# A change to a kernel

A Trainium2 kernel in raw Bass. Each change is traced through the code before it is run; then its result is given, and at the end why.

## The inputs

From the reference program:

~~~python
kernel_name = 'mk_adj_seq_d1_adj_r2_26f61b'
~~~

The reference program's inputs, by name, type and shape:

~~~text
x: float32 [4096, 256]
adj: int32 [4096, 4096]
L0_gnn_Wq: float32 [256, 256]
L0_gnn_bq: float32 [256]
L0_gnn_Wk: float32 [256, 256]
L0_gnn_bk: float32 [256]
L0_gnn_Wv: float32 [256, 256]
L0_gnn_bv: float32 [256]
L0_gnn_Wo: float32 [256, 256]
L0_gnn_bo: float32 [256]
L0_gnn_W1: float32 [1024, 256]
L0_gnn_b1: float32 [1024]
L0_gnn_W2: float32 [256, 1024]
L0_gnn_b2: float32 [256]
L0_gnn_ln1_g: float32 [256]
L0_gnn_ln1_b: float32 [256]
L0_gnn_ln2_g: float32 [256]
L0_gnn_ln2_b: float32 [256]
~~~

## The kernel

This version passes the check below. Parts that the changes do not touch are left out, as marked.

~~~python
from contextlib import ExitStack
import concourse.bass as bass
from concourse import mybir
# ... lines 4 to 10 stand in the diff
P = 128
N = 4096
D = 256
HEADS = 8
DK = D // HEADS
FF = 1024
EPS = 1e-5
TILES = N // P
GROUP = 4
GROUPS = TILES // GROUP
KC = D // P
FC = FF // P
SCALE = 1.0 / float(DK) ** 0.5
NEG = -1.0e9
MISSING = -1.0e30
BANK = 512
BANKS = 8
FOUND = 8
# ... lines 29 to 45 stand in the diff
class At:
    def __init__(self, g, j, g0):
        self.g = g + j // GROUP if j >= GROUP else g
        self.j = j % GROUP
        self.g0 = g0 + j // GROUP
        self.rep = GROUP * self.g0 + self.j
        self.par = self.rep % 2
# ... lines 53 to 66 left out
    def next(self):
        return At(self.g, self.j + 1, self.g0)
def build(nc, x, xT, adj, wqkvT, bq, bk, bqkv, woT, bo, w1T, b1, w2T, b2, g1, be1, g2, be2, out):
    with ExitStack() as ctx:
        def sb(name, shape, dt=F32):
            return ctx.enter_context(nc.sbuf_tensor(name, shape, dt))
        def sem(name):
            return ctx.enter_context(nc.semaphore(name))
        def flat(ap):
            return ap.rearrange("p a b -> p (a b)")
        ps = ctx.enter_context(nc.psum_tensor("ps", [P, BANKS, BANK], F32))
        QE, SMALL, ELL, POST, ME, ACC = 0, 2, 3, 4, 6, 7
        wqkv = sb("wqkv", [P, KC, 3 * D])
        wo = sb("wo", [P, KC, D])
        w1 = sb("w1", [P, KC, FF])
        w2 = sb("w2", [P, FC, D])
        bias_qkv = sb("bias_qkv", [P, 3 * D])
# ... lines 84 to 86 left out
        rows = {n: sb("row_" + n, [P, D]) for n in ("bo", "b2", "g1", "be1", "g2", "be2")}
        ident = sb("ident", [P, P])
        not_ident = sb("not_ident", [P, P])
        before = sb("before", [P, P])
# ... lines 91 to 99 left out
        q_all = sb("q_all", [P, TILES, D])
        kv_dram = nc.dram_tensor("kv_table", (N, 2 * D), F32, kind="Internal").ap()
        kv_self = [sb(f"kv_self{i}", [P, 2 * D]) for i in range(2)]
# ... lines 103 to 113 left out
        MOST = [max(NCH[i::2]) for i in range(2)]
# ... lines 115 to 117 left out
        spread = sb("spread", [P, REST * FOUND * HEADS])
        slot_hot = [sb(f"slot_hot{i}", [P, MOST[i] * (16 if i == 0 else 8)]) for i in range(2)]
        slot_of = [sb(f"slot_of{i}", [P, MOST[i]]) for i in range(2)]
# ... lines 121 to 134 stand in the diff
        recip = sb("recip", [P, HEADS])
        flag = sb("flag", [P, 1], I32)
        flag_f = sb("flag_f", [P, 1])
# ... lines 138 to 145 stand in the diff
        s_kv_out = [sem("s_kv_out0"), sem("s_kv_out1")]
        adj_loaded = [sem("adj_loaded0"), sem("adj_loaded1")]
        diag_clear = sem("diag_clear")
# ... lines 149 to 166 left out
        product_ready = sem("product_ready")
# ... lines 168 to 175 left out
        top_all_ready = sem("top_all_ready")
        me_ps = sem("me_ps")
        below_ready = sem("below_ready")
        probs_ready = sem("probs_ready")
        weighted = sem("weighted")
        acc_ps = sem("acc_ps")
# ... lines 182 to 196 left out
        post = {"g": GROUP, **views, **post_signals("p_")}
        ff_flat = flat(post_buffers["ffT"][:])
        xbuf = ff_flat[:, 0:2 * KC * GROUP * P].rearrange("p (b k n) -> p b k n", b=2, k=KC)
        words = NCH[0] * ROOM[0] * HEADS
        spread_of = [ff_flat[:, 0:words], spread[:]]
        rt_of = [ff_flat[:, words:words + NCH[0] * P].rearrange("p (c n) -> p c n", n=P), rt[0][:], rt[1][:]]
        lots = words + NCH[0] * P
        picked_of = [ff_flat[:, lots:lots + NCH[0] * ROOM[0]], picked[:]]
        absent_of = [ff_flat[:, lots + NCH[0] * ROOM[0]:lots + 2 * NCH[0] * ROOM[0]], absent[:]]
# ... lines 206 to 217 stand in the diff
        gstat = sb("gstat", [P, 4])
        gpost = {"g": 1, **{n: (v[:, 0:1] if n in ("ctx", "x", "h1", "stats", "mv", "rstd") else v) for n, v in views.items()},
                 **post_signals("g_")}
        gpost["ctxT"] = post_buffers["ctxT"][:, :, 0:P]
        gpost["ffT"] = post_buffers["ffT"][:, :, 0:P]
        (s_gx, s_gkt_ps, s_gkt, s_gadj, s_gmask, s_gdiag, s_gxq, s_gqt_ps, s_gqt, s_gscores, s_gmasked, s_gmax, s_gnm,
# ... lines 224 to 230 stand in the diff
        x_rows = x.rearrange("(t p) d -> p t d", p=P)
        out_rows = out.rearrange("(t p) d -> p t d", p=P)
        xT_cols = xT.rearrange("(k p) n -> p k n", p=P)
        def wait(eng, s, value):
            if not isinstance(value, int) or value > 0:
                eng.wait_ge(s, value)
        def unit_range(q):
            return q.total(U_AT)
        def per_unit(table, q, u):
            at = unit_range(q) + u
            return table[:, bass.ds(at, 1)] if not isinstance(at, int) else table[:, at:at + 1]
        def lists(q, u):
            if q.rep == 0:
# ... lines 244 to 249 stand in the diff
            a = adj_buf[q.par]
            cols = EDGES[q.rep]
            dve.wait_ge(adj_loaded[q.par], (q.g * 2 + q.j // 2 + 1) * 16)
            diag = a[:, bass.ds(q.t * P, P)] if not isinstance(q.t, int) else a[:, q.t * P:(q.t + 1) * P]
            wait(dve, extracted, q.t)
            nc.vector.tensor_tensor(diag, diag, not_ident[:], ALU.mult).then_inc(diag_clear, 1)
# ... lines 256 to 284 left out
        def count_act(act, q):
            act.wait_ge(diag_clear, q.t + 1)
            wait(act, counted, q.t)
            for u in range(q.nseg):
                lo, hi = EDGES[q.rep][u], EDGES[q.rep][u + 1]
                last = nc.scalar.activation(counted_out[:, lo:hi], adj_buf[q.par][:, lo:hi], ACT.Copy,
                                            accum_out=per_unit(counts, q, u))
            last.then_inc(counted, 1)
# ... lines 293 to 337 left out
        def distance_act(act, q):
            wait(act, me_ps, q.t - 1)
            if q.rep == 0:
                act.wait_ge(s_qkv_ps, TILES)
            act.wait_ge(starts_ready, q.g + 1)
            for u in range(q.nseg):
                w = q.per * P
                last = nc.scalar.activation(flat(rt_of[buf(q)])[:, u * w:(u + 1) * w], edge_no[:, 0:w], ACT.Abs,
                                            bias=per_unit(neg_mid, q, u))
            last.then_inc(distance, 1)
        def rt_dve(dve, q):
            dve.wait_ge(distance, q.t + 1)
            for u in range(q.nseg):
                w = q.per * P
                part = flat(rt_of[buf(q)])[:, u * w:(u + 1) * w]
                last = nc.vector.tensor_scalar(part, part, per_unit(half, q, u), None, ALU.is_le)
            last.then_inc(rt_ready, 1)
        def lists_pe(pe, q, prefixes):
            pe.wait_ge(rt_ready, q.t + 1)
            pe.wait_ge(starts_ready, prefixes)
            wait(pe, onehot_ready, q.t)
            w = q.room + 2
            for c in range(q.nch):
                last = nc.tensor.matmul(ps[:, SMALL, c * w:(c + 1) * w], rt_of[buf(q)][:, c, :], lists(q, c // q.per),
                                        start=True, stop=True)
            last.then_inc(lists_ps, 1)
        def hot(q):
            return slot_hot[q.par][:, 0:q.nch * q.room].rearrange("p (c k) -> p c k", k=q.room)
        def cols_dve(dve, q):
# ... lines 367 to 370 left out
            nc.vector.tensor_tensor(slots.rearrange("p (u c) -> p u c", c=q.per),
                                    edge_col[:, 0:q.per].unsqueeze(1).to_broadcast([P, q.nseg, q.per]),
                                    at[:, :, q.room].rearrange("p (u c) -> p u c", c=q.per), ALU.subtract).then_inc(slots_ready, 1)
            nc.vector.tensor_copy(row_of[q.par][:, 0:q.nch], at[:, :, q.room + 1])
            dve.wait_ge(slots_ready, q.t + 1)
            nc.vector.tensor_tensor(hot(q), slot_no[:, 0:q.room].unsqueeze(1).to_broadcast([P, q.nch, q.room]),
                                    slots.unsqueeze(2).to_broadcast([P, q.nch, q.room]), ALU.is_equal).then_inc(hot_ready, 1)
            dve.wait_ge(hot_ready, q.t + 1)
            wait(dve, cols_ready, q.t)
# ... lines 380 to 398 stand in the diff
            wait(act, acc_ps, q.t - 1)
            rows_at = bass.ds(q.t * P, P) if not isinstance(q.t, int) else slice(q.t * P, (q.t + 1) * P)
            act.dma_start(kv_self[q.par][:], kv_dram[rows_at, :]).then_inc(self_loaded[q.par], 16)
        def q_tile(q):
            return q_all[:, bass.ds(q.t, 1), :] if not isinstance(q.t, int) else q_all[:, q.t:q.t + 1, :]
        def fills(q):
# ... lines 405 to 411 stand in the diff
                    last = nc.tensor.matmul(ps[:, bank, c * D:(c + 1) * D], rt_of[buf(q)][:, c0 + c, :], flat(q_tile(q)),
                                            start=True, stop=True)
                last.then_inc(qe_ps, 1)
        def scores_dve(dve, q):
            dve.wait_ge(gathered[q.par], (q.total(G_AT) + q.nch) * 16)
            for bank, c0, n, place, number in fills(q):
# ... lines 418 to 442 stand in the diff
            pe.wait_ge(onehot_ready, q.t + 1)
            w = q.room * HEADS
            for u in range(q.nseg):
                for c in range(q.per):
                    k = u * q.per + c
                    bank, off = ELL + u * w // BANK, u * w % BANK
                    last = nc.tensor.matmul(ps[:, bank, off:off + w], onehot_of[buf(q)][:, k, :],
                                            spread_of[1 if q.rep else 0][:, k * w:(k + 1) * w], start=(c == 0), stop=(c == q.per - 1))
            last.then_inc(ell_ps, 1)
        def top_dve(dve, q):
            wait(dve, ell_masked, q.t)
            for u in range(q.nseg):
                last = nc.vector.tensor_scalar(absent_of[1 if q.rep else 0][:, u * q.room:(u + 1) * q.room], slot_no[:, 0:q.room], per_unit(counts, q, u), MISSING,
                                               ALU.is_ge, ALU.mult)
            last.then_inc(absent_ready, 1)
            dve.wait_ge(absent_ready, q.t + 1)
            dve.wait_ge(ell_ps, q.t + 1)
            k = q.nseg * q.room
            masked = spread_of[1 if q.rep else 0][:, 0:k * HEADS]
            src = flat(ps[:, ELL:ELL + (k * HEADS + BANK - 1) // BANK, :])[:, 0:k * HEADS]
            nc.vector.tensor_tensor(masked.rearrange("p (k h) -> p k h", h=HEADS), src.rearrange("p (k h) -> p k h", h=HEADS),
                                    absent_of[1 if q.rep else 0][:, 0:k].unsqueeze(2).to_broadcast([P, k, HEADS]), ALU.add).then_inc(ell_masked, 1)
# ... lines 465 to 488 stand in the diff
            last.then_inc(weighted, 1)
        def sum_pe(pe, q):
            pe.wait_ge(weighted, q.t + 1)
# ... lines 492 to 498 stand in the diff
            wait(dve, ctx_ready, q.t)
            nc.vector.reciprocal(recip[:], ps[:, ACC, 0:HEADS]).then_inc(recip_ready, 1)
            dve.wait_ge(recip_ready, q.t + 1)
            if q.j == 0:
                wait(dve, post["ctxT_ps"], q.g)
            nc.vector.tensor_tensor(post["ctx"][:, q.j, :].rearrange("p (h d) -> p h d", d=DK),
                                    ps[:, ACC, HEADS:HEADS + D].rearrange("p (h d) -> p h d", d=DK),
                                    recip[:].unsqueeze(2).to_broadcast([P, HEADS, DK]), ALU.mult).then_inc(ctx_ready, 1)
# ... lines 507 to 509 left out
        def post_store(sp, q, n, t):
            sp.wait_ge(q["final"], n + 1)
# ... lines 512 to 519 left out
        def post_pe_ctx(pe, q, n, bank, ctx_sem, ctx_value):
            pe.wait_ge(ctx_sem, ctx_value)
            wait(pe, q["res2"], n)
            transposed(pe, q["ctx"], q["g"], bank, q["ctxT_ps"])
        def post_pe_attn(pe, q, n, bank):
            pe.wait_ge(q["ctxT_done"], n + 1)
# ... lines 526 to 530 left out
        def post_pe_h1(pe, q, n, bank):
            pe.wait_ge(q["h1_done"], n + 1)
            transposed(pe, q["h1"], q["g"], bank, q["h1T_ps"])
        def post_pe_ff(pe, q, n, bank, fs):
            for f in fs:
                if f == 0:
                    pe.wait_ge(q["h1T"], n + 1)
                if f >= 2:
                    pe.wait_ge(q["ff"], n * FC + f - 1)
                for k in range(KC):
                    last = nc.tensor.matmul(ps[:, bank + f % 2, 0:q["g"] * P], w1[:, k, f * P:(f + 1) * P], q["ctxT"][:, k, :],
                                            start=(k == 0), stop=(k == KC - 1))
                last.then_inc(q["ff_ps"], 1)
        def post_pe_out(pe, q, n, bank, js):
            for j in js:
                if j == 0:
                    pe.wait_ge(q["ff"], (n + 1) * FC)
                for f in range(FC):
                    last = nc.tensor.matmul(ps[:, bank + j * D // BANK, j * D % BANK:j * D % BANK + D],
                                            q["ffT"][:, f, j * P:(j + 1) * P], w2[:, f, :], start=(f == 0), stop=(f == FC - 1))
                if j == q["g"] - 1:
                    last.then_inc(q["out_ps"], 1)
        def post_act_copy(act, q, n, bank, ready, done):
            w = KC * q["g"] * P
            act.wait_ge(q[ready], n + 1)
            src = flat(ps[:, bank:bank + (w + BANK - 1) // BANK, :])[:, 0:w]
            nc.scalar.copy(q["ctxT"], src.rearrange("p (k n) -> p k n", k=KC)).then_inc(q[done], 1)
        def post_act_ff(act, q, n, bank, fs):
            for f in fs:
                act.wait_ge(q["ff_ps"], n * FC + f + 1)
                nc.scalar.activation(q["ffT"][:, f, :], ps[:, bank + f % 2, 0:q["g"] * P], ACT.Relu,
                                     bias=bias_1T[:, f:f + 1]).then_inc(q["ff"], 1)
        def post_dve_sum(dve, q, n, bank, k):
            g = q["g"]
            w = g * D
            src = flat(ps[:, bank:bank + (w + BANK - 1) // BANK, :])[:, 0:w]
            ps_ready, other, add, res, mv_done = ((q["attn_ps"], q["x_biased"], q["x"], q["res1"], q["mv1"]) if k == 0 else
# ... lines 568 to 700 left out
        def general_dve(dve):
            with dve.Fori(0, TILES) as t:
                dve.wait_ge(s_gadj, (t + 1) * 16)
                nc.vector.tensor_tensor(gadj[:, bass.ds(t * P, P)], gadj[:, bass.ds(t * P, P)], ident[:], ALU.add).then_inc(s_gdiag, 1)
                dve.wait_ge(s_gdiag, t + 1)
                nc.vector.tensor_scalar(gmask, gadj, 0.0, NEG, ALU.is_equal, ALU.mult).then_inc(s_gmask, 1)
                dve.wait_ge(s_gmask, t + 1)
                for h in range(HEADS):
                    n = t * HEADS + h
                    dve.wait_ge(s_gscores, n + 1)
                    nc.vector.tensor_tensor(gS, flat(ps[:]), gmask, ALU.add).then_inc(s_gmasked, 1)
                    dve.wait_ge(s_gmasked, n + 1)
                    nc.vector.tensor_reduce(gstat[:, 0:1], gS, AX_X, ALU.max).then_inc(s_gmax, 1)
                    dve.wait_ge(s_gmax, n + 1)
                    nc.vector.tensor_scalar(gstat[:, 1:2], gstat[:, 0:1], -SCALE, None, ALU.mult).then_inc(s_gnm, 1)
# ... lines 716 to 719 left out
                    nc.vector.tensor_scalar(gpost["ctx"][:, 0, h * DK:(h + 1) * DK], ps[:, BANKS - 1, 0:DK], gstat[:, 3:4], None,
                                            ALU.mult).then_inc(s_gctx, 1)
# ... lines 722 to 725 left out
        def general(eng, path):
            eng.wait_ge(flag_ready, 1)
            eng.wait_ge(post["stored"], GROUPS * 16)
            raised = eng.value_load(flag[0:1, 0:1], min_val=0, max_val=1)
            with eng.If(raised > 0):
# ... lines 731 to 740 stand in the diff
        block = ctx.enter_context(nc.Block())
        @block.sync
        def _(sp):
            def load_adj(q):
                wait(sp, extracted, q.t - 1)
# ... lines 746 to 763 stand in the diff
            general(sp, general_sync)
        @block.gpsimd
        def _(pool):
            for t, v in ((ident, 0.0), (neg_half, -0.5), (eps_col, EPS), (not_ident, 1.0), (before, 1.0), (all_ones, 1.0),
                         (ones8, 1)):
                nc.gpsimd.memset(t[:], v).then_inc(s_const, 1)
            for b in adj_buf:
                nc.gpsimd.memset(b[:, N:N + FOUND], 1).then_inc(s_const, 1)
            pool.wait_ge(s_const, 9)
            diagonal = [[-1, P]]
            nc.gpsimd.affine_select(out=ident[:], in_=ident[:], compare_op=ALU.not_equal, fill=1.0, base=0,
                                    pattern=diagonal, channel_multiplier=1).then_inc(s_const, 1)
            nc.gpsimd.affine_select(out=not_ident[:], in_=not_ident[:], compare_op=ALU.not_equal, fill=0.0, base=0,
                                    pattern=diagonal, channel_multiplier=1).then_inc(s_const, 1)
            nc.gpsimd.affine_select(out=before[:], in_=before[:], compare_op=ALU.is_gt, fill=0.0, base=0,
                                    pattern=[[1, P]], channel_multiplier=-1).then_inc(s_const, 1)
            exact = {"allow_small_or_imprecise_dtypes": True}
            nc.gpsimd.iota(row_1[:], [[1, P]], base=1, channel_multiplier=0, **exact).then_inc(s_const, 1)
            nc.gpsimd.iota(edge_no[:], [[1, 3 * P]], base=0, channel_multiplier=0, **exact).then_inc(s_const, 1)
            nc.gpsimd.iota(edge_col[:], [[P, 3]], base=0, channel_multiplier=1, **exact).then_inc(s_const, 1)
            nc.gpsimd.iota(slot_no[:], [[1, max(ROOM)]], base=0, channel_multiplier=0, **exact).then_inc(s_const, 1)
            nc.gpsimd.iota(first_idx[:, :, ROOM[0] + 1], [[0, NSEG[0]]], base=1, channel_multiplier=1, **exact).then_inc(s_const, 1)
            nc.gpsimd.iota(idx_all[:, :, FOUND + 1], [[0, UNITS - NSEG[0]]], base=1, channel_multiplier=1, **exact).then_inc(s_const, 1)
            u = 0
            while u < UNITS:
                t = [i for i in range(TILES) if U_AT[i] <= u < U_AT[i + 1]][0]
                end = t
                while end < TILES and CHUNKS[end] == CHUNKS[t]:
# ... lines 792 to 820 stand in the diff
                    if j == 0 and g0 > 0:
                        post_pool_bias(pool, post, n)
                    if j == 1 and g0 > 0:
                        post_pool_affine(pool, post, n, 0)
                    if j == 2 and g0 > 0:
                        post_pool_b2(pool, post, n)
# ... lines 827 to 834 left out
                post_pool_affine(pool, post, n, 1)
                post_store(pool, post, n, n * GROUP)
# ... lines 837 to 844 stand in the diff
            for name, src in (("bo", bo), ("b2", b2), ("g1", g1), ("be1", be1), ("g2", g2), ("be2", be2)):
                act.dma_start(rows[name][:], src.to_broadcast([P, D])).then_inc(s_weights, 16)
            def take(t, par, i):
                act.wait_ge(s_qkv_ps, t + 1)
                wait(act, s_kv_out[par], i * 16)
# ... lines 850 to 864 stand in the diff
            distance_act(act, At(0, 0, 0))
            distance_act(act, At(0, 1, 0))
            def group(g, g0):
                n = g - 1
                for j in range(GROUP):
                    q = At(g, j, g0)
# ... lines 871 to 888 stand in the diff
                        wait(act, post["res1"], g)
                        act.wait_ge(acc_ps, 1)
                        post_load(act, post, g, g * GROUP)
            loops(act, group)
            n = GROUPS - 1
            post_act_copy(act, post, n, POST, "ctxT_ps", "ctxT_done")
            post_act_copy(act, post, n, POST, "h1T_ps", "h1T")
            post_act_ff(act, post, n, POST, range(FC))
# ... lines 897 to 907 stand in the diff
                        for at, cols in ((bank, slice(D, 3 * D)), (bank + 1, slice(0, D))):
                            for k in range(KC):
                                last = nc.tensor.matmul(ps[:, at, 0:cols.stop - cols.start], xbuf[:, half_no, k, r * P:(r + 1) * P],
                                                        wqkv[:, k, cols], start=(k == 0), stop=(k == KC - 1))
                        last.then_inc(s_qkv_ps, 1)
            project(0)
# ... lines 914 to 957 stand in the diff
            n = GROUPS - 1
            post_pe_ctx(pe, post, n, POST, ctx_ready, TILES)
            post_pe_attn(pe, post, n, POST)
# ... lines 961 to 965 left out
        def _(dve):
            dve.wait_ge(s_const, CONSTS)
            dve.wait_ge(s_holds, HOLDS)
            def extract(g, j, g0):
                q = At(g, j, g0)
                extract_dve(dve, q, q.total(HUNT_AT))
# ... lines 972 to 975 left out
            with dve.Fori(2, 4) as g:
                for j in range(GROUP):
                    extract(g, j, 2)
# ... lines 979 to 1012 stand in the diff
            loops(dve, group)
            for n in (GROUPS - 2, GROUPS - 1):
                for k in ((1,) if n == GROUPS - 2 else (0, 1)):
                    post_dve_sum(dve, post, n, POST, k)
                    post_dve_norm(dve, post, n, k)
            nc.vector.tensor_reduce(flag_f[:], flat(bad[:]), AX_X, ALU.max).then_inc(flag_link, 1)
# ... lines 1019 to 1052 left out
~~~

## The check

Each version is built for the chip and then run in the instruction-level simulator with its race detector on. The run must end, and the outputs must be finite and agree with the reference within bounds. A version can fail by a data race, a semaphore race, a deadlock, NaN or inf, wrong values, a read of memory that it has not written, or a refusal by the build. The simulator fills memory that was never written with NaN and refuses most reads of bytes that still belong to an earlier tile.

## Change 1, to the kernel above

~~~diff
--- before.py
+++ after.py
@@ -4,7 +4,6 @@
 ALU = mybir.AluOpType
 ACT = mybir.ActivationFunctionType
 F32 = mybir.dt.float32
-BF16 = mybir.dt.bfloat16
 I32 = mybir.dt.int32
 U32 = mybir.dt.uint32
 AX_X = mybir.AxisListType.X
@@ -29,17 +28,19 @@
 EDGES = [[0, 27, 94, 203, 353, 543, 774, 1047, 1360, 1713, 2108, 2544, 3020, 3537, N],
          [0, 448, 1792, N], [0, 448, 1792, N], [0, 1024, N]] + [[0, 1024, N]] * 4 + [[0, N]] * (TILES - 8)
 ROOM = [16] + [8] * (TILES - 1)
-CHUNKS = [1] + [2] * 7 + [3] * 8 + [3, 2, 2, 2] * 4
+CHUNKS = [1] + [2] * 7 + [3] * 4 + [2] * (TILES - 12)
 NSEG = [len(e) - 1 for e in EDGES]
 NCH = [NSEG[t] * CHUNKS[t] for t in range(TILES)]
 FILLS = [(c + 1) // 2 for c in NCH]
 UNITS = sum(NSEG)
 AHEAD = 16
+LAG = 2
 def running(values):
     out = [0]
     for v in values:
         out.append(out[-1] + v)
     return out
+KV_AT = [0, NCH[0], 0, NCH[2]] + [NCH[2] + NCH[3], NCH[0], 0, NCH[2]] * (TILES // GROUP - 1)
 U_AT = running(NSEG)
 F_AT = running(FILLS)
 G_AT = [sum(NCH[i] for i in range(t % 2, t, 2)) for t in range(TILES + 2)]
@@ -121,14 +122,13 @@
         row_of = [sb(f"row_of{i}", [P, MOST[i]]) for i in range(2)]
         col_of = [sb(f"col_of{i}", [P, MOST[i]], U32) for i in range(2)]
         picked = sb("picked", [P, REST * FOUND])
-        kv = [sb(f"kv{i}", [P, MOST[i], 2 * D]) for i in range(2)]
+        kv_slots = sb("kv_slots", [P, NCH[0] + NCH[1], 2 * D])
         product = [sb(f"product{i}", [P, 2, D]) for i in range(2)]
-        product_self = sb("product_self", [P, D])
-        s_e = sb("s_e", [P, MOST[0], HEADS])
-        s_self = sb("s_self", [P, HEADS])
+        s_e = [sb(f"s_e{i}", [P, MOST[i], HEADS]) for i in range(2)]
+        s_self = [sb(f"s_self{i}", [P, HEADS]) for i in range(2)]
         absent = sb("absent", [P, max(NSEG[1:]) * FOUND])
         top = sb("top", [P, HEADS])
-        top_all = sb("top_all", [P, HEADS])
+        top_all = [sb(f"top_all{i}", [P, HEADS]) for i in range(2)]
         below = sb("below", [P, MOST[0] + 1, HEADS])
         spare_dve = sb("spare_dve", [P, GROUP])
         spare_pool = sb("spare_pool", [P, GROUP])
@@ -138,8 +138,10 @@
         s_const = sem("s_const")
         s_holds = sem("s_holds")
         HOLDS = len([t for t in range(TILES) if t == 0 or CHUNKS[t] != CHUNKS[t - 1]])
+        s_first_weights = sem("s_first_weights")
         s_weights = sem("s_weights")
         s_x = [sem("s_x0"), sem("s_x1")]
+        s_x_later = [sem("s_x_later0"), sem("s_x_later1")]
         s_qkv_ps = sem("s_qkv_ps")
         s_qkv_raw = sem("s_qkv_raw")
         s_qkv = sem("s_qkv")
@@ -206,12 +208,12 @@
         onehot_of = [x_h1[:].rearrange("p a b c -> p (a b c)")[:, 0:NCH[0] * P].rearrange("p (c n) -> p c n", n=P),
                      onehot[0][:], onehot[1][:]]
         gKT = q_all[:].rearrange("p t d -> p (t d)").rearrange("p (k n) -> p k n", k=KC)
-        gmask = flat(kv[0][:])[:, 0:N]
+        gmask = flat(kv_slots[:])[:, 0:N]
         gS = adj_buf[1][:, 0:N].bitcast(F32)
         gadj = adj_buf[0][:, 0:N]
         gXT = xbuf[:, 0]
         gx = xbuf[:, 1, :, 0:P]
-        g_small = flat(kv[1][:])
+        g_small = flat(kv_slots[:])[:, N:]
         gQT = g_small[:, 0:KC * P].rearrange("p (k n) -> p k n", k=KC)
         gPT = g_small[:, KC * P:KC * P + 8 * P]
         gV = g_small[:, KC * P + 8 * P:KC * P + 8 * P + TILES * DK].rearrange("p (t d) -> p t d", d=DK)
@@ -224,7 +226,7 @@
          s_gprobs, s_gpt_ps, s_gpt, s_gpv, s_grl, s_gctx, s_gv) = [sem(n) for n in (
             "s_gx s_gkt_ps s_gkt s_gadj s_gmask s_gdiag s_gxq s_gqt_ps s_gqt s_gscores s_gmasked s_gmax s_gnm "
             "s_gprobs s_gpt_ps s_gpt s_gpv s_grl s_gctx s_gv").split()]
-        WEIGHT_DMAS = 8 + len(rows)
+        WEIGHT_DMAS = 6 + len(rows)
         CONSTS = 18
         PT_TILES = 8
         PT_PARTS = TILES // PT_TILES
@@ -244,6 +246,8 @@
                 return first_idx[:, u, :]
             at = unit_range(q) + u - NSEG[0]
             return flat(idx_all[:, bass.ds(at, 1), :]) if not isinstance(at, int) else idx_all[:, at, :]
+        def kv(q):
+            return kv_slots[:, KV_AT[q.rep]:KV_AT[q.rep] + q.nch, :]
         def buf(q):
             return 0 if q.rep == 0 else 1 + q.par
         def extract_dve(dve, q, n):
@@ -380,19 +384,23 @@
             pick = picked_of[1 if q.rep else 0][:, 0:q.nch * q.room].rearrange("p (c k) -> p c k", k=q.room)
             nc.vector.tensor_tensor(pick, hot(q), at[:, :, 0:q.room], ALU.mult).then_inc(picked_ready, 1)
             dve.wait_ge(picked_ready, q.t + 1)
-            wait(dve, acc_ps, q.t - 1)
             with nc.allow_low_precision(reason="one whole number below 4096 and zeros"):
                 nc.vector.tensor_reduce(col_of[q.par][:, 0:q.nch], pick, AX_X, ALU.add).then_inc(cols_ready, 1)
+        def onehot_dve(dve, q):
+            wait(dve, acc_ps, q.t - 1)
             for c in range(q.nch):
                 last = nc.vector.tensor_scalar(onehot_of[buf(q)][:, c, :], row_1[:], row_of[q.par][:, c:c + 1], None, ALU.is_equal)
             last.then_inc(onehot_ready, 1)
         def gather_pool(pool, q):
             pool.wait_ge(cols_ready, q.t + 1)
-            wait(pool, acc_ps, q.t - 1)
+            if q.rep in (2, 3):
+                pool.wait_ge(acc_ps, 1)
+            else:
+                wait(pool, acc_ps, q.t - 3)
             if not isinstance(q.t, int):
                 nc.gpsimd.tensor_tensor(spare_pool[:, q.j:q.j + 1], eps_col[:, 0:1], eps_col[:, 0:1], ALU.add)
             for c in range(q.nch):
-                nc.gpsimd.indirect_dma_start(kv[q.par][:, c, :], None, kv_dram,
+                nc.gpsimd.indirect_dma_start(kv(q)[:, c, :], None, kv_dram,
                                              bass.IndirectOffsetOnAxis(ap=col_of[q.par][:, c:c + 1], axis=0)
                                              ).then_inc(gathered[q.par], 16)
         def self_load(act, q):
@@ -405,7 +413,7 @@
             for f in range(q.fills):
                 place = q.first_fill + f
                 yield QE + place % 2, 2 * f, min(2, q.nch - 2 * f), place, q.total(F_AT) + f
-        def spread_queries_pe(pe, q, only=None):
+        def spread_queries_pe(pe, q):
             for i, (bank, c0, n, place, number) in enumerate(fills(q)):
                 wait(pe, product_ready, number if place == 0 else number - 1)
                 for c in range(n):
@@ -418,25 +426,25 @@
                 dve.wait_ge(qe_ps, number + 1)
                 wait(dve, scores_ready, number if place == 0 else number - 1)
                 nc.vector.tensor_tensor(product[place % 2][:, 0:n, :], ps[:, bank, 0:n * D].rearrange("p (c d) -> p c d", d=D),
-                                        kv[q.par][:, c0:c0 + n, 0:D], ALU.mult).then_inc(product_ready, 1)
+                                        kv(q)[:, c0:c0 + n, 0:D], ALU.mult).then_inc(product_ready, 1)
                 dve.wait_ge(product_ready, number + 1)
                 if c0 == 0:
-                    wait(dve, below_ready, q.t)
-                nc.vector.tensor_reduce(s_e[:, c0:c0 + n, :].rearrange("p c h -> p (c h)"),
+                    wait(dve, below_ready, q.t - 1)
+                nc.vector.tensor_reduce(s_e[q.par][:, c0:c0 + n, :].rearrange("p c h -> p (c h)"),
                                         product[place % 2][:, 0:n, :].rearrange("p c (h d) -> p (c h) d", d=DK), AX_X, ALU.add
                                         ).then_inc(scores_ready, 1)
         def self_dve(dve, q):
             dve.wait_ge(self_loaded[q.par], (q.g * 2 + q.j // 2 + 1) * 16)
-            wait(dve, self_score, q.t)
-            nc.vector.tensor_tensor(product_self[:].unsqueeze(1), q_tile(q), kv_self[q.par][:, 0:D].unsqueeze(1), ALU.mult).then_inc(self_product, 1)
+            keys = kv_self[q.par][:, 0:D]
+            nc.vector.tensor_tensor(keys.unsqueeze(1), q_tile(q), keys.unsqueeze(1), ALU.mult).then_inc(self_product, 1)
             dve.wait_ge(self_product, q.t + 1)
-            nc.vector.tensor_reduce(s_self[:], product_self[:].rearrange("p (h d) -> p h d", d=DK), AX_X, ALU.add).then_inc(self_score, 1)
+            nc.vector.tensor_reduce(s_self[q.par][:], keys.rearrange("p (h d) -> p h d", d=DK), AX_X, ALU.add).then_inc(self_score, 1)
         def spread_dve(dve, q):
             dve.wait_ge(scores_ready, q.total(F_AT) + q.fills)
             w = q.room * HEADS
             dst = spread_of[1 if q.rep else 0][:, 0:q.nch * w].rearrange("p (c k h) -> p c k h", k=q.room, h=HEADS)
             nc.vector.tensor_tensor(dst, hot(q).unsqueeze(3).to_broadcast([P, q.nch, q.room, HEADS]),
-                                    s_e[:, 0:q.nch, :].unsqueeze(2).to_broadcast([P, q.nch, q.room, HEADS]), ALU.mult
+                                    s_e[q.par][:, 0:q.nch, :].unsqueeze(2).to_broadcast([P, q.nch, q.room, HEADS]), ALU.mult
                                     ).then_inc(spread_ready, 1)
         def ell_pe(pe, q):
             pe.wait_ge(spread_ready, q.t + 1)
@@ -465,24 +473,24 @@
             dve.wait_ge(ell_masked, q.t + 1)
             nc.vector.tensor_reduce(top[:], masked.rearrange("p (k h) -> p h k", h=HEADS), AX_X, ALU.max).then_inc(top_ready, 1)
             dve.wait_ge(top_ready, q.t + 1)
-            nc.vector.tensor_tensor(top_all[:], top[:], s_self[:], ALU.max).then_inc(top_all_ready, 1)
+            nc.vector.tensor_tensor(top_all[q.par][:], top[:], s_self[q.par][:], ALU.max).then_inc(top_all_ready, 1)
         def me_pe(pe, q):
             pe.wait_ge(top_all_ready, q.t + 1)
             for c in range(q.nch):
-                last = nc.tensor.matmul(ps[:, ME, c * HEADS:(c + 1) * HEADS], rt_of[buf(q)][:, c, :], top_all[:], start=True, stop=True)
+                last = nc.tensor.matmul(ps[:, ME, c * HEADS:(c + 1) * HEADS], rt_of[buf(q)][:, c, :], top_all[q.par][:], start=True, stop=True)
             last.then_inc(me_ps, 1)
         def below_dve(dve, q):
             dve.wait_ge(me_ps, q.t + 1)
-            nc.vector.tensor_tensor(below[:, q.nch, :], s_self[:], top_all[:], ALU.subtract)
-            nc.vector.tensor_tensor(flat(below[:, 0:q.nch, :]), flat(s_e[:, 0:q.nch, :]), ps[:, ME, 0:q.nch * HEADS], ALU.subtract
+            nc.vector.tensor_tensor(below[:, q.nch, :], s_self[q.par][:], top_all[q.par][:], ALU.subtract)
+            nc.vector.tensor_tensor(flat(below[:, 0:q.nch, :]), flat(s_e[q.par][:, 0:q.nch, :]), ps[:, ME, 0:q.nch * HEADS], ALU.subtract
                                     ).then_inc(below_ready, 1)
         def probs_act(act, q):
             act.wait_ge(below_ready, q.t + 1)
-            nc.scalar.activation(kv[q.par][:, 0:q.nch, D - HEADS:D], below[:, 0:q.nch, :], ACT.Exp, scale=SCALE)
+            nc.scalar.activation(kv(q)[:, :, D - HEADS:D], below[:, 0:q.nch, :], ACT.Exp, scale=SCALE)
             nc.scalar.activation(kv_self[q.par][:, D - HEADS:D], below[:, q.nch, :], ACT.Exp, scale=SCALE).then_inc(probs_ready, 1)
         def weight_dve(dve, q):
             dve.wait_ge(probs_ready, q.t + 1)
-            for v, p, n in ((kv[q.par][:, 0:q.nch, D:2 * D], kv[q.par][:, 0:q.nch, D - HEADS:D], q.nch),
+            for v, p, n in ((kv(q)[:, :, D:2 * D], kv(q)[:, :, D - HEADS:D], q.nch),
                             (kv_self[q.par][:, D:2 * D].unsqueeze(1), kv_self[q.par][:, D - HEADS:D].unsqueeze(1), 1)):
                 v = v.rearrange("p c (h d) -> p c h d", d=DK)
                 last = nc.vector.tensor_tensor(v, v, p.unsqueeze(3).to_broadcast([P, n, HEADS, DK]), ALU.mult)
@@ -492,7 +500,7 @@
             wait(pe, ctx_ready, q.t)
             w = slice(D - HEADS, 2 * D)
             for c in range(q.nch):
-                nc.tensor.matmul(ps[:, ACC, 0:D + HEADS], onehot_of[buf(q)][:, c, :], kv[q.par][:, c, w], start=(c == 0), stop=False)
+                nc.tensor.matmul(ps[:, ACC, 0:D + HEADS], onehot_of[buf(q)][:, c, :], kv(q)[:, c, w], start=(c == 0), stop=False)
             nc.tensor.matmul(ps[:, ACC, 0:D + HEADS], ident[:], kv_self[q.par][:, w], start=False, stop=True).then_inc(acc_ps, 1)
         def ctx_dve(dve, q):
             dve.wait_ge(acc_ps, q.t + 1)
@@ -731,10 +739,8 @@
                 path(eng)
             eng.wait_ge(flag_ready, 1)
         def loops(eng, group):
-            group(0, 0)
-            group(1, 1)
-            with eng.Fori(2, 4) as g:
-                group(g, 2)
+            for g in range(4):
+                group(g, g)
             with eng.Fori(4, GROUPS - 1) as g:
                 group(g, 4)
             group(GROUPS - 1, GROUPS - 1)
@@ -746,18 +752,11 @@
                 wait(sp, counted, q.t - 1)
                 rows_at = bass.ds(q.t * P, P) if not isinstance(q.t, int) else slice(q.t * P, (q.t + 1) * P)
                 sp.dma_start(adj_buf[q.par][:, 0:N], adj[rows_at, :]).then_inc(adj_loaded[q.par], 16)
-            def load_x(c):
-                wait(sp, s_qkv_ps, (c - 1) * GROUP)
-                sp.dma_start(xbuf[:, c % 2], xT_cols[:, :, c * GROUP * P:(c + 1) * GROUP * P]).then_inc(s_x[c % 2], 16)
-            load_x(0)
-            load_x(1)
             load_adj(At(0, 0, 0))
-            load_adj(At(0, 1, 0))
-            for k in range(1, AHEAD // 2):
-                for t in (2 * k, 2 * k + 1):
-                    load_adj(At(t // GROUP, t % GROUP, t // GROUP))
-                if k + 1 < GROUPS:
-                    load_x(k + 1)
+            for c in range(2):
+                sp.dma_start(xbuf[:, c], xT_cols[:, :, c * GROUP * P:(c + 1) * GROUP * P]).then_inc(s_x[c], 16)
+            for t in range(1, AHEAD):
+                load_adj(At(t // GROUP, t % GROUP, t // GROUP))
             with sp.Fori(AHEAD // GROUP, GROUPS) as g:
                 for j in range(GROUP):
                     load_adj(At(g, j, AHEAD // GROUP))
@@ -792,29 +791,39 @@
                     end += 1
                 nc.gpsimd.memset(holds[:, u:U_AT[end]], float(CHUNKS[t] * P)).then_inc(s_holds, 1)
                 u = U_AT[end]
-            pool.wait_ge(s_weights, 16 * WEIGHT_DMAS)
-            with pool.Fori(0, TILES // 2) as i:
-                for par in range(2):
-                    t = i * 2 + par
-                    pool.wait_ge(s_qkv_raw, t + 1)
-                    nc.gpsimd.tensor_tensor(q_all[:, bass.ds(t, 1), :], q_all[:, bass.ds(t, 1), :],
-                                            bias_qkv[:, 0:D].unsqueeze(1), ALU.add)
-                    nc.gpsimd.tensor_tensor(kv_self[par][:], kv_self[par][:], bias_qkv[:, D:3 * D], ALU.add).then_inc(s_qkv, 1)
-                    pool.wait_ge(s_qkv, t + 1)
-                    pool.dma_start(kv_dram[bass.ds(t * P, P), :], kv_self[par][:]).then_inc(s_kv_out[par], 16)
+            pool.wait_ge(s_first_weights, 2 * 16)
+            def add_biases(t, par):
+                pool.wait_ge(s_qkv_raw, t + 1)
+                q_at = q_all[:, bass.ds(t, 1), :] if not isinstance(t, int) else q_all[:, t:t + 1, :]
+                nc.gpsimd.tensor_tensor(q_at, q_at, bias_qkv[:, 0:D].unsqueeze(1), ALU.add)
+                nc.gpsimd.tensor_tensor(kv_self[par][:], kv_self[par][:], bias_qkv[:, D:3 * D], ALU.add).then_inc(s_qkv, 1)
+                pool.wait_ge(s_qkv, t + 1)
+                rows_at = bass.ds(t * P, P) if not isinstance(t, int) else slice(t * P, (t + 1) * P)
+                pool.dma_start(kv_dram[rows_at, :], kv_self[par][:]).then_inc(s_kv_out[par], 16)
+            def project_pair(i, last):
+                for half_no in range(2):
+                    for r in range(GROUP):
+                        add_biases((i * 2 + half_no) * GROUP + r, r % 2)
+                    if not last:
+                        cols = ((i + 1) * 2 + half_no) * GROUP * P
+                        pool.dma_start(xbuf[:, half_no], xT_cols[:, :, bass.ds(cols, GROUP * P)]).then_inc(s_x_later[half_no], 16)
+            with pool.Fori(0, GROUPS // 2 - 1) as i:
+                project_pair(i, False)
+            project_pair(GROUPS // 2 - 1, True)
             for par in range(2):
                 pool.wait_ge(s_kv_out[par], TILES // 2 * 16)
             gather_pool(pool, At(0, 0, 0))
+            gather_pool(pool, At(0, 1, 0))
             def group(g, g0):
                 n = g - 1
                 for j in range(GROUP):
                     q = At(g, j, g0)
+                    if q.rep + 2 < TILES:
+                        gather_pool(pool, q.next().next())
                     if j == 0 and g0 > 1:
                         post_pool_rstd(pool, post, n - 1, 1)
                     if j == 1 and g0 > 0:
                         post_pool_rstd(pool, post, n, 0)
-                    if q.rep + 1 < TILES:
-                        gather_pool(pool, q.next())
                     if j == 0 and g0 > 1:
                         post_pool_affine(pool, post, n - 1, 1)
                         post_store(pool, post, n - 1, (n - 1) * GROUP)
@@ -837,8 +846,10 @@
             general(pool, general_pool)
         @block.scalar
         def _(act):
-            for dst, src in ((wqkv, wqkvT.rearrange("(k p) n -> p k n", p=P)), (bias_qkv, bqkv.to_broadcast([P, 3 * D])),
-                             (wo, woT.rearrange("(k p) n -> p k n", p=P)),
+            for dst, src in ((wqkv, wqkvT.rearrange("(k p) n -> p k n", p=P)), (bias_qkv, bqkv.to_broadcast([P, 3 * D]))):
+                act.dma_start(dst[:], src).then_inc(s_first_weights, 16)
+            count_act(act, At(0, 0, 0))
+            for dst, src in ((wo, woT.rearrange("(k p) n -> p k n", p=P)),
                              (w1, w1T.rearrange("(k p) n -> p k n", p=P)), (w2, w2T.rearrange("(k p) n -> p k n", p=P)),
                              (bias_qT, bq), (bias_kT, bk), (bias_1T, b1)):
                 act.dma_start(dst[:], src).then_inc(s_weights, 16)
@@ -850,15 +861,21 @@
                 nc.scalar.copy(kv_self[par][:], ps[:, 6 * par, :])
                 q_at = q_all[:, bass.ds(t, 1), :] if not isinstance(t, int) else q_all[:, t:t + 1, :]
                 nc.scalar.copy(q_at, ps[:, 6 * par + 1:6 * par + 2, 0:D]).then_inc(s_qkv_raw, 1)
-            for i in range(8):
+            for i in range(LAG):
                 take(2 * i, 0, i)
                 take(2 * i + 1, 1, i)
-                count_act(act, At(i // GROUP, i % GROUP, i // GROUP))
-            with act.Fori(2, 4) as g:
+            def take_and_count(g, g0):
                 for j in range(GROUP):
-                    for par in range(2):
-                        take(g * 8 + 2 * j + par, par, g * GROUP + j)
-                    count_act(act, At(g, j, 2))
+                    i = g * GROUP + j + LAG
+                    if GROUP * g0 + j + LAG < TILES // 2:
+                        take(i * 2, 0, i)
+                        take(i * 2 + 1, 1, i)
+                    if GROUP * g0 + j > 0:
+                        count_act(act, At(g, j, g0))
+            take_and_count(0, 0)
+            take_and_count(1, 1)
+            take_and_count(2, 2)
+            take_and_count(3, 3)
             for par in range(2):
                 act.wait_ge(s_kv_out[par], TILES // 2 * 16)
             self_load(act, At(0, 0, 0))
@@ -871,18 +888,17 @@
                     later = g0 > 0
                     if q.rep + 1 < TILES:
                         self_load(act, q.next())
-                    if j == 0 and later:
-                        post_act_copy(act, post, n, POST, "ctxT_ps", "ctxT_done")
-                    if j == 2 and later:
+                    if q.rep + 2 < TILES:
+                        distance_act(act, q.next().next())
+                    if later and j == 2:
                         post_act_copy(act, post, n, POST, "h1T_ps", "h1T")
-                        post_act_ff(act, post, n, POST, range(0, 4))
-                    if j == 3 and later:
+                    if later and j == 3:
                         post_act_ff(act, post, n, POST, range(6, 8))
                     probs_act(act, q)
-                    if j == 2 and later:
-                        post_act_ff(act, post, n, POST, range(4, 6))
-                    if q.rep + 2 < TILES:
-                        distance_act(act, q.next().next())
+                    if later and j == 0:
+                        post_act_copy(act, post, n, POST, "ctxT_ps", "ctxT_done")
+                    if later and j == 2:
+                        post_act_ff(act, post, n, POST, range(0, 6))
                     if g0 < 4:
                         count_act(act, At(g, j + AHEAD, g0))
                     if j == 3:
@@ -897,11 +913,13 @@
             general(act, general_act)
         @block.tensor
         def _(pe):
-            pe.wait_ge(s_weights, 16 * WEIGHT_DMAS)
-            pe.wait_ge(s_const, CONSTS)
+            pe.wait_ge(s_first_weights, 2 * 16)
             def project(i):
                 for half_no in range(2):
-                    pe.wait_ge(s_x[half_no], (i + 1) * 16)
+                    if isinstance(i, int):
+                        pe.wait_ge(s_x[half_no], 16)
+                    else:
+                        pe.wait_ge(s_x_later[half_no], i * 16)
                     for r in range(GROUP):
                         bank = 6 * (r % 2)
                         wait(pe, s_qkv_raw, (i * 2 + half_no) * GROUP + r - 1)
@@ -914,44 +932,53 @@
             with pe.Fori(1, GROUPS // 2) as i:
                 project(i)
             pe.wait_ge(s_qkv, TILES)
+            pe.wait_ge(s_weights, 16 * WEIGHT_DMAS)
+            pe.wait_ge(s_const, CONSTS)
             for g in range(4):
                 starts_pe(pe, g, g)
-            lists_pe(pe, At(0, 0, 0), 4)
-            spread_queries_pe(pe, At(0, 0, 0))
+            t0, t1 = At(0, 0, 0), At(0, 1, 0)
+            lists_pe(pe, t0, 4)
+            spread_queries_pe(pe, t0)
+            lists_pe(pe, t1, 4)
+            ell_pe(pe, t0)
+            me_pe(pe, t0)
+            spread_queries_pe(pe, t1)
             def group(g, g0):
                 n = g - 1
                 for j in range(GROUP):
                     q = At(g, j, g0)
                     later = g0 > 0
+                    if q.rep + 2 < TILES:
+                        lists_pe(pe, q.next().next(), g + 4 if g0 < 4 else GROUPS)
+                    if later and j == 2:
+                        post_pe_h1(pe, post, n, POST)
+                    if later and j == 3:
+                        post_pe_ff(pe, post, n, POST, range(6, 8))
                     if q.rep + 1 < TILES:
-                        lists_pe(pe, q.next(), g + 4 if g0 < 4 else GROUPS)
+                        ell_pe(pe, q.next())
                     if later and j == 0:
                         post_pe_ctx(pe, post, n, POST, ctx_ready, g * GROUP)
+                    if q.rep + 2 < TILES and FILLS[q.rep + 2] <= 2:
+                        spread_queries_pe(pe, q.next().next())
                     if later and j == 2:
-                        post_pe_ff(pe, post, n, POST, range(0, 2))
-                    if later and j == 3:
-                        post_pe_ff(pe, post, n, POST, range(6, 8))
-                    ell_pe(pe, q)
-                    if later and j == 2:
-                        post_pe_ff(pe, post, n, POST, range(2, 4))
+                        post_pe_ff(pe, post, n, POST, range(0, 3))
                     if later and j == 3:
                         post_pe_out(pe, post, n, POST, range(0, 1))
-                    me_pe(pe, q)
+                    sum_pe(pe, q)
+                    if later and j == 2:
+                        post_pe_ff(pe, post, n, POST, range(3, 4))
+                    if later and j == 3:
+                        post_pe_out(pe, post, n, POST, range(1, 2))
+                    if q.rep + 1 < TILES:
+                        me_pe(pe, q.next())
+                    if q.rep + 2 < TILES and FILLS[q.rep + 2] > 2:
+                        spread_queries_pe(pe, q.next().next())
                     if later and j == 0:
                         post_pe_attn(pe, post, n, POST)
                     if later and j == 2:
-                        post_pe_ff(pe, post, n, POST, range(4, 5))
-                    if later and j == 3:
-                        post_pe_out(pe, post, n, POST, range(1, 2))
-                    sum_pe(pe, q)
-                    if later and j == 1:
-                        post_pe_h1(pe, post, n, POST)
-                    if later and j == 2:
-                        post_pe_ff(pe, post, n, POST, range(5, 6))
+                        post_pe_ff(pe, post, n, POST, range(4, 6))
                     if later and j == 3:
                         post_pe_out(pe, post, n, POST, range(2, 4))
-                    if q.rep + 1 < TILES:
-                        spread_queries_pe(pe, q.next())
                 if g0 < 4:
                     starts_pe(pe, g + 4, g0 + 4)
             loops(pe, group)
@@ -979,34 +1006,49 @@
                 starts_over(dve, g, 2)
             for g in range(4):
                 starts_dve(dve, g, g)
-            rt_dve(dve, At(0, 0, 0))
-            cols_dve(dve, At(0, 0, 0))
+            t0, t1 = At(0, 0, 0), At(0, 1, 0)
+            rt_dve(dve, t0)
+            cols_dve(dve, t0)
+            onehot_dve(dve, t0)
+            rt_dve(dve, t1)
+            scores_dve(dve, t0)
+            self_dve(dve, t0)
+            spread_dve(dve, t0)
+            cols_dve(dve, t1)
+            top_dve(dve, t0)
+            onehot_dve(dve, t1)
             def group(g, g0):
                 n = g - 1
                 for j in range(GROUP):
                     q = At(g, j, g0)
                     later = g0 > 0
+                    q1, q2 = q.next(), q.next().next()
+                    if q2.rep < TILES:
+                        rt_dve(dve, q2)
+                    if q1.rep < TILES:
+                        scores_dve(dve, q1)
+                    below_dve(dve, q)
+                    if q1.rep < TILES:
+                        self_dve(dve, q1)
+                        spread_dve(dve, q1)
+                    if q2.rep < TILES:
+                        cols_dve(dve, q2)
+                    weight_dve(dve, q)
                     if g0 > 1 and j == 0:
                         post_dve_sum(dve, post, n - 1, POST, 1)
                     if later and j == 1:
                         post_dve_sum(dve, post, n, POST, 0)
-                    if q.rep + 1 < TILES:
-                        rt_dve(dve, q.next())
-                    scores_dve(dve, q)
-                    self_dve(dve, q)
-                    spread_dve(dve, q)
+                    if q1.rep < TILES:
+                        top_dve(dve, q1)
+                    if g0 < 4:
+                        extract(g, j + AHEAD, g0)
                     if g0 > 1 and j == 0:
                         post_dve_norm(dve, post, n - 1, 1)
                     if later and j == 1:
                         post_dve_norm(dve, post, n, 0)
-                    if q.rep + 1 < TILES:
-                        cols_dve(dve, q.next())
-                    top_dve(dve, q)
-                    if g0 < 4:
-                        extract(g, j + AHEAD, g0)
-                    below_dve(dve, q)
-                    weight_dve(dve, q)
                     ctx_dve(dve, q)
+                    if q2.rep < TILES:
+                        onehot_dve(dve, q2)
                 if g0 < 4:
                     starts_over(dve, g + 4, g0 + 4)
                     starts_dve(dve, g + 4, g0 + 4)
~~~

### Trace

1. Hunks in order.
 - BF16 dropped. CHUNKS becomes [1], seven 2s, four 3s, twenty 2s. LAG and KV_AT are new.
 - kv becomes kv_slots (20 chunks). product_self goes. s_e, s_self and top_all become pairs.
 - s_first_weights and s_x_later[2] are new. gmask and g_small are re-aliased. WEIGHT_DMAS becomes 12.
 - onehot_dve is split off cols_dve and takes the acc_ps wait with it. gather_pool waits change.
 - scores/self/spread/top/me/below/probs/weight/sum use the new buffers.
 - Groups 2 and 3 are unrolled. x loads 2..7 move to Pool. ACT takes run LAG ahead of counts.
 - PE, DVE, ACT and Pool group bodies run the next tile's front half inside tile q.

2. Sizes. NSEG is 14,3,3,2,2,2,2,2, then 1. NCH is 14,6,6,4, then 4 four times, 3 four times, 2 to the end. FILLS is 7,3,3,2, then 2 through tile 11, then 1. kv_slots has 14+6 = 20 chunks, what kv[0] and kv[1] held together. Removing product_self frees 1 KiB; the doubled small buffers add about 0.3 KiB. g_small has 10240-4096 = 6144 words against 3072 before. Space closes.

3. Do KV_AT ranges collide? t0 0-13, t1 14-19, t2 0-5, t3 6-9, t4 10-13, t5 14-17, t6 0-3, t7 6-9, t8 10-12. t2 and t3 overlay t0 and wait `acc_ps` 1, t0's sum. t4 overlays t0 and waits 1; t5 waits 2 (t1), t6 waits 3 (t2), t7 waits 4 (t3). In the loop rep is 16..21 and q.t-3 names tile q-4. Each reuse is covered.

4. Can two gathers of one parity mix on `gathered[par]`? gather(q+2) waits `cols_ready` q+3. cols(q+2) is DVE iteration q, and scores(q), which waits for all of tile q's increments, ran in iteration q-1 (t0 in the prologue). The increments are separated. The same order protects col_of, whose old acc_ps wait is gone, and slot_hot: gather(q) has finished and spread_dve(q) has read hot before cols(q+2) writes.

5. First phase. PE waits s_x[half] 16 for i=0 and s_x_later[half] 16, 32, 48 for i=1..3. Pool issues those three per half. Could Pool overwrite xbuf under a matmul? It issues after `s_qkv_raw` of the half's last tile, which ACT posts after `s_qkv_ps`. Safe, with one DMA in flight per semaphore. The last pair is issued with last=True, so no fourth load.

6. ACT takes: i=0,1, then 4g+j+2 up to 15, sixteen pairs. Counts: 0, then 1..15. take waits s_kv_out[par] ≥ 16i, and Pool stores wait on no count directly. count(t) waits only for DVE extraction and the sync load. No cycle.

7. Weights: two DMAs give s_first_weights 32; six plus six rows give 192 = 16*12. Pool no longer waits s_weights; does it read rows early? Its post functions follow gather waits on cols_ready, which comes from lists_pe, after PE's s_weights wait. Projection uses no Pool constants. ACT's bias_1T read follows the same chain.

8. DVE/PE prologue. spread(t0) fills alternate with scores(t0), which is issued before DVE needs lists_ps 2. lists(t1) waits rt_ready 2 and onehot_ready 1, both issued earlier. ell(t0) covers banks 3..6; top(t0) reads them before me(t0) writes bank 6. spread(t1) fill number 9 waits product_ready 8, met by scores(t1) in iteration 0; that needs earlier fills, gather(t1) and rt(t2), whose distance waits me_ps 1. It advances.

9. Iteration 0 to 1: spread(t2) has three fills and comes after me(t1); fill 12 waits product 11, made in DVE iteration 1, which needs me_ps 2, acc_ps 1 and gather(t2), all already issued. t3's two fills precede sum(1) and wait 12 and 13, made by scores(t2) before weight(1). t4 waits for all 15, made by scores(t3) in iteration 2.

10. Paired buffers. scores(q+1) waits below_ready q, so below(q-1) has read s_e and s_self of that parity. top_all(q+1) is written after below(q-1), which waited me(q-1). below(q+1) follows weight(q), which waited probs_ready. me(q+1) writes bank ME only after top_all_ready(q+1), behind below(q)'s read, which finished before probs_ready. spread(q+1) writes spread after top(q) is done.

11. In-place self product: keys columns are multiplied and reduced, then ACT writes D-HEADS:D after below_ready. ell_ps orders s_self's write before top's read, since spread_dve follows it on the strict FIFO. The reload waits acc_ps of tile q-1. Safe.

12. rt: distance(q+2) waits me_ps q+1. lists, spread and me of tile q are all issued no later than me(q). onehot(q+2) waits acc_ps q+1. Bank SMALL: lists(q+2) waits onehot_ready q+2, behind cols(q+1)'s reads. starts_pe's bank is left out; the prefixes argument of lists_pe suits SMALL, and cols(q+2) is finished by weighted(q) before sum(q).

13. Post work. j=0: PE's ctx waits res2, which DVE reaches after weight(q), needing lists(q+2) and me(q), both issued earlier. ctxT copy follows probs(q); attn comes after. j=1: sum(n,0), Pool rstd, norm, Pool affine. j=2: h1 waits h1_done; ff 0..2 need h1T, copied before probs, and ACT ff f-2; ff 3..5 follow in order. j=3: ff 6,7 precede probs on ACT and ell on PE; out waits ff 8(n+1). ctx_dve at j=0 waits ctxT_ps g, issued before sum(q). No cycle appears.

14. Unrolling: group(2,2) and group(3,3) give rep 8..15 with the true CHUNKS. Loop reps 16..21 all have 2 chunks, so the period holds. HOLDS counts 4 runs, matching the Pool memsets. Are 256 edges enough for tiles 12 on? The input is not printed; an overflow should raise the flag and take the general path.

15. DVE builds q.next().next() unguarded in the last group, rep 32 and 33. The rest of At's constructor is left out; an index into a 32-entry table there would stop the build. The printed lines show no such access, and uses are guarded by rep < TILES.

16. Forecast: every moved wait is replaced by a chain found above. The riskiest new access is the gather of t+4's slots two tiles ahead, closed by `wait(pool, acc_ps, q.t - 3)` and the acc_ps 1 wait for t2, t3. What remains is the unseen constructor and the edge capacity. A pass is expected.

Verdict before the run: it passes the check (chance of passing: 80 in 100).

### Result

The version passed the check.

## Why change 1 passed

A near version failed with a semaphore race:

~~~text
SemaphoreRace: DVE (I-7070) waits for semaphore $132 gathered1 >= 512, which can be met by Pool (I-804) (incremented it to 496), Pool (I-807) (incremented it to 512) and also by Pool (I-807) (incremented it to 512), Pool (I-810) (incremented it to 528): on hardware the wait may pass after either.
~~~

From that version to this one:

~~~diff
--- before.py
+++ after.py
@@ -29,5 +29,5 @@
          [0, 448, 1792, N], [0, 448, 1792, N], [0, 1024, N]] + [[0, 1024, N]] * 4 + [[0, N]] * (TILES - 8)
 ROOM = [16] + [8] * (TILES - 1)
-CHUNKS = [1] + [2] * 7 + [3] * 8 + [3, 2, 2, 2] * 4
+CHUNKS = [1] + [2] * 7 + [3] * 4 + [2] * (TILES - 12)
 NSEG = [len(e) - 1 for e in EDGES]
 NCH = [NSEG[t] * CHUNKS[t] for t in range(TILES)]
@@ -740,8 +740,6 @@
             eng.wait_ge(flag_ready, 1)
         def loops(eng, group):
-            group(0, 0)
-            group(1, 1)
-            with eng.Fori(2, 4) as g:
-                group(g, 2)
+            for g in range(4):
+                group(g, g)
             with eng.Fori(4, GROUPS - 1) as g:
                 group(g, 4)
~~~

The place where this could most easily break is the look-ahead across a loop edge. `gather_pool(pool, q.next().next())` emits `q.nch` gathers, a build-time count taken from `q.rep`, while the tile number may be a run-time value. Rule, from the code: the `rep` under which a tile is gathered must give the same chunk count as the `rep` under which its gathers are awaited.

Near version: in `with eng.Fori(2, 4) as g: group(g, 2)`, j = 3 looks ahead to rep 13. On trip g = 3 that is tile 17. NCH[13] was 3, but NCH[17] was 2. Odd tiles before 17 give 6+4+4+4+3+3+3+3 = 30 chunks, so Pool raised `gathered1` to 496, 512 and 528 (I-804, I-807, I-810). `group(g, 4)` takes tile 17 as rep 17, and `scores_dve` waits for (30+2)*16 = 512 while a third gather is in flight. The message names these values; the tile is inferred from them.

Here `for g in range(4): group(g, g)` gives tile 17 rep 17 on every engine, with 2 chunks. The remaining loop meets the edge at tiles 28 and 29, named as reps 20 and 21; all have 2 chunks. The older kernel was protected because its gathers looked only one tile ahead (its `distance_act` already looked two ahead, but posts one increment per tile whatever the chunk count): tile 16 as rep 12 had 3 and 3, tile 28 as rep 20 had 3 and 3. Unrolling with the old `CHUNKS` would also match by this count (not run).

On a chip. No chip run of this version is shown, and a pass in the simulator leaves that open.

The trace in hindsight. Step 14 decided it: "group(2,2) and group(3,3) give rep 8..15 with the true CHUNKS", and reps 16..21 all have 2 chunks. It did not spell out the last trip, where reps 20 and 21 stand for tiles 28 and 29. The recounts hold: 20 chunk slots, 192 for the later weights, fills 12 and 13, 15 fills before t4. Step 12 rested on a left-out bank for `starts_pe`, step 14 on the unprinted input, step 15 on the left-out part of `At`. The pass settles that the constructor accepts reps 32 and 33 and that the outputs agreed for this input; it does not show whether the general path was taken.

To carry over. When a look-ahead in a loop with a run-time index grows from one tile to two, check at the loop's last trip that each tile reached past the edge has the same build-time chunk count under the loop's `rep` as under the `rep` its consumer uses.
